# A change to a kernel

A Trainium2 kernel in raw Bass. Each change is traced through the code before it is run; then its result is given, and at the end why.

## The inputs

From the reference program:

~~~python
kernel_name = 'mk_adj_resnorm_d1_adj_r2_9d6381'
_drawn_inputs = setup_inputs
def setup_inputs(seed: int=0):
    np.random.seed(seed)
    _w = jnp.asarray
    def _rec_inputs():
        import jax
        import jax.numpy as jnp
        _gk = jax.random.key(seed)
        x = -0.0005207 + 1.001 * jax.random.normal(jax.random.fold_in(_gk, 1), (4096, 128), jnp.float32)
        _w = (1.0 + jnp.arange(4096, dtype=jnp.float32)) ** (-0.5)
        _w = _w / _w.mean()
        _pij = jnp.clip(0.000488281 * _w[:, None] * _w[None, :], 0.0, 1.0)
        _a = jax.random.uniform(jax.random.fold_in(_gk, 2), (4096, 4096)) < _pij
        _a = jnp.logical_or(_a, jnp.eye(4096, dtype=bool))
        _af = _a.astype(jnp.float32)
        _af = _af * jax.random.uniform(jax.random.fold_in(_gk, 3), (4096, 4096), jnp.float32, 0.05, 1)
        adj = _af
        return (x, adj)
    x, adj = _rec_inputs()
    def _L0_gnn_setup():
        import jax, jax.numpy as jnp
        import numpy as np
        N = 4096
        D = 128
        L = 3
        def _cxin_conv(x, a, eps, W, b):
            ax = a @ x
            h = ax + (1.0 + eps[0]) * ax
            for i in range(L):
                h = jax.nn.relu(h @ W[i].T + b[i])
            return h
        key = jax.random.key(seed)
        ks = jax.random.split(key, 8)
        s = 1.0 / np.sqrt(D)
        return {'x1': jax.random.normal(ks[0], (N, D), jnp.float32), 'x2': jax.random.normal(ks[1], (N, D), jnp.float32), 'G1': jax.random.uniform(ks[2], (N, N), jnp.float32), 'G2': jax.random.uniform(ks[3], (N, N), jnp.float32), 'eps1': jnp.zeros((1,), jnp.float32), 'eps2': jnp.zeros((1,), jnp.float32), 'W1': jax.random.normal(ks[4], (L, D, D), jnp.float32) * s, 'b1': jnp.zeros((L, D), jnp.float32), 'W2': jax.random.normal(ks[5], (L, D, D), jnp.float32) * s, 'b2': jnp.zeros((L, D), jnp.float32), 'Wm': jax.random.normal(ks[6], (D, 2 * D), jnp.float32) * (1.0 / np.sqrt(2 * D)), 'bm': jnp.zeros((D,), jnp.float32)}
    _L0_gnn_all = _L0_gnn_setup()
    _L0_gnn_in = {k: v for k, v in _L0_gnn_all.items() if k in ('x2', 'eps1', 'eps2', 'W1', 'b1', 'W2', 'b2', 'Wm', 'bm')}
    del _L0_gnn_all
    return {'x': x, 'adj': adj, 'L0_gnn_x2': _L0_gnn_in['x2'], 'L0_gnn_eps1': _L0_gnn_in['eps1'], 'L0_gnn_eps2': _L0_gnn_in['eps2'], 'L0_gnn_W1': _L0_gnn_in['W1'], 'L0_gnn_b1': _L0_gnn_in['b1'], 'L0_gnn_W2': _L0_gnn_in['W2'], 'L0_gnn_b2': _L0_gnn_in['b2'], 'L0_gnn_Wm': _L0_gnn_in['Wm'], 'L0_gnn_bm': _L0_gnn_in['bm']}
def setup_inputs(seed=0):
    import zlib
    import numpy as np
    out = dict(_drawn_inputs(seed))
    spreads = {'L0_gnn_b1': (0.0, 0.1), 'L0_gnn_b2': (0.0, 0.1), 'L0_gnn_bm': (0.0, 0.1)}
    factors = {}
    for name, (base, spread) in spreads.items():
        noise = np.random.default_rng([zlib.crc32(name.encode()), seed]).standard_normal(out[name].shape)
        drawn = base * np.exp(spread * noise) if base else spread * noise
        out[name] = jnp.asarray(drawn.astype(out[name].dtype))
    for name, factor in factors.items():
        out[name] = (out[name] * factor).astype(out[name].dtype)
    return out
~~~

## The kernel

This version passes the check below.

~~~python
from contextlib import ExitStack
import concourse.bass as bass
from concourse import mybir
ALU = mybir.AluOpType
ACT = mybir.ActivationFunctionType
F32 = mybir.dt.float32
F32R = mybir.dt.float32r
P = 128
N = 4096
D = 128
LAYERS = 3
T = N // P
COLS = 512
HALF = COLS // 2
CHUNKS = N // COLS
LAST = CHUNKS - 1
TILES = COLS // P
GSLOTS = 2
GROUPS = T // GSLOTS
GCOLS = GSLOTS * COLS
RING = 8
LOADS = 4
XSLOTS = 4
XPIECES = T // XSLOTS
XCOLS = XSLOTS * D
XPG = XSLOTS // GSLOTS
EPS = 1e-5
NW = 2 * LAYERS + 2
STAGES = LAYERS + 1
LAGS = [3] * GROUPS
FIRST_LAGS = [0] * 13 + [1, 2, 3]
LAST_LAGS = [3] * 12 + [4, 5, 6, 6]
BY_SLOT = 3
NORM_STEP = 13
EARLY = (4, 2, 0)
WARM = 9
FILL = (3, 0, 2)
TAIL = ([(0, 0, None), (0, 1, None), (0, 2, None), (1, 0, 0), (1, 0, 1), (0, 3, None)]
        + [(1, n, half) for n in range(1, STAGES) for half in range(2)])
def columns(half):
    return slice(0, COLS) if half is None else slice(half * HALF, (half + 1) * HALF)
def tiles_of(half):
    cols = columns(half)
    return slice(cols.start // P, cols.stop // P)
def count(m, per_chunk, n, half):
    return m * per_chunk + (n + 1 if half is None else 2 * n + half + 1)
def build(nc, x1, x2, adj, wts, bias, eps, bm, out):
    with ExitStack() as ctx:
        def sb(name, shape, dt=F32):
            return ctx.enter_context(nc.sbuf_tensor(name, shape, dt))
        def pb(name):
            return ctx.enter_context(nc.psum_tensor(name, [P, COLS], F32))
        def sem(name):
            return ctx.enter_context(nc.semaphore(name))
        x1_sb = sb("x1_sb", [P, T * D])
        x2_in = sb("x2_in", [P, 2, XCOLS])
        x_hi = sb("x_hi", [P, 2, T * D], F32R)
        x_lo = sb("x_lo", [P, 2, T * D], F32R)
        a_in = sb("a_in", [P, LOADS, GCOLS])
        a_hi = sb("a_hi", [P, RING, GCOLS], F32R)
        a_lo = sb("a_lo", [P, RING, GCOLS], F32R)
        w_in = sb("w_in", [P, NW, D])
        w_hi = sb("w_hi", [P, NW, D], F32R)
        w_lo = sb("w_lo", [P, NW, D], F32R)
        bias_sb = sb("bias_sb", [P, 2 * LAYERS])
        eps_sb = sb("eps_sb", [P, 2])
        gain = sb("gain", [P, 2])
        bm_sb = sb("bm_sb", [P, 1])
        ident = sb("ident", [P, P])
        ln_eps = sb("ln_eps", [P, 1])
        zeros = sb("zeros", [P, COLS], F32R)
        h = sb("h", [P, 2, COLS])
        h_hi = sb("h_hi", [P, 2, COLS], F32R)
        h_lo = sb("h_lo", [P, 2, COLS], F32R)
        merged_sb = sb("merged_sb", [P, COLS])
        y = sb("y", [P, COLS])
        stats = sb("stats", [P, TILES, 6])
        mv = sb("mv", [P, TILES, 2])
        std = sb("std", [P, TILES])
        rstd = sb("rstd", [P, TILES])
        normed = sb("normed", [P, COLS])
        acc = [pb(f"acc{b}") for b in range(2)]
        mlp = [pb(f"mlp{b}") for b in range(2)]
        merged = pb("merged")
        turned = pb("turned")
        spare = pb("spare")
        mlp2_half = [mlp[1], spare]
        merged_half = [merged, mlp[0]]
        turned_half = [turned, acc[0]]
        a_loaded = [sem(f"a_loaded{s}") for s in range(LOADS)]
        first_loaded = [sem(f"first_loaded{g}") for g in range(BY_SLOT)]
        x_loaded = [[sem(f"x{b + 1}_loaded{s}") for s in range(2)] for b in range(2)]
        w_loaded = sem("w_loaded")
        small_loaded = sem("small_loaded")
        first_hi_ready = sem("first_hi_ready")
        first_lo_ready = sem("first_lo_ready")
        a_hi_ready = sem("a_hi_ready")
        a_lo_ready = sem("a_lo_ready")
        x_hi_ready = sem("x_hi_ready")
        x_lo_ready = sem("x_lo_ready")
        w_hi_ready = sem("w_hi_ready")
        w_lo_ready = sem("w_lo_ready")
        zeros_ready = sem("zeros_ready")
        gain_ready = sem("gain_ready")
        ln_eps_ready = sem("ln_eps_ready")
        ident_zero = sem("ident_zero")
        ident_ready = sem("ident_ready")
        acc1_done = sem("acc1_done")
        group_used = sem("group_used")
        layer_done = [sem(f"layer_done{b}") for b in range(2)]
        h_ready = [sem(f"h_ready{b}") for b in range(2)]
        h_hi_ready = [sem(f"h_hi_ready{b}") for b in range(2)]
        h_lo_ready = [sem(f"h_lo_ready{b}") for b in range(2)]
        merge_done = sem("merge_done")
        merged_ready = sem("merged_ready")
        turn_done = sem("turn_done")
        y_ready = sem("y_ready")
        stats_ready = sem("stats_ready")
        var_ready = sem("var_ready")
        std_ready = sem("std_ready")
        rstd_ready = sem("rstd_ready")
        norm_ready = sem("norm_ready")
        stored = sem("stored")
        normed_free = sem("normed_free")
        last_stored = sem("last_stored")
        adj_rows = adj.rearrange("c g p n -> (c g p) n")
        x_pieces = [x.rearrange("(p j t) d -> j p (t d)", p=P, j=XPIECES) for x in (x1, x2)]
        out_chunks = out.rearrange("(p c t) d -> p c (t d)", p=P, c=CHUNKS)
        block = ctx.enter_context(nc.Block())
        @block.sync
        def _(sp):
            def load_group(c, g):
                if isinstance(c, int) and c == 0:
                    if g >= LOADS:
                        sp.wait_ge(a_lo_ready, g - LOADS + 1)
                else:
                    sp.wait_ge(a_lo_ready, c * GROUPS + (g - LOADS + 1))
                sp.dma_start(a_in[:, g % LOADS, :],
                             adj_rows[bass.ds((c * GROUPS + g) * P, P), :]).then_inc(a_loaded[g % LOADS], 16)
            def load_x(j, b):
                if j >= 2:
                    sp.wait_ge(x_lo_ready, 2 * (j - 2) + b + 1)
                dst = x1_sb[:, j * XCOLS:(j + 1) * XCOLS] if b == 0 else x2_in[:, j % 2, :]
                sp.dma_start(dst, x_pieces[b][j]).then_inc(x_loaded[b][j % 2], 16)
            load_x(0, 0)
            for g in range(GROUPS):
                if g < BY_SLOT:
                    for u, loaded in ((0, first_loaded[g]), (1, a_loaded[g])):
                        cols = slice(u * COLS, (u + 1) * COLS)
                        sp.dma_start(a_in[:, g, cols], adj_rows[g * P:(g + 1) * P, cols]).then_inc(loaded, 16)
                else:
                    load_group(0, g)
                if g == 0:
                    load_x(0, 1)
                if (g + 1) % XPG == 0 and (g + 1) // XPG < XPIECES:
                    load_x((g + 1) // XPG, 0)
                    load_x((g + 1) // XPG, 1)
                if g == 12:
                    sp.dma_start(w_in[:, :, :], wts).then_inc(w_loaded, 16)
            with sp.Fori(1, CHUNKS) as c:
                for g in range(GROUPS):
                    load_group(c, g)
            for half in range(2):
                sp.wait_ge(norm_ready, LAST * TILES + tiles_of(half).stop)
                sp.dma_start(out_chunks[:, LAST, columns(half)], normed[:, columns(half)]).then_inc(last_stored, 16)
            sp.wait_ge(last_stored, 32)
        @block.gpsimd
        def _(pool):
            pool.dma_start(bias_sb[:, :], bias).then_inc(small_loaded, 16)
            pool.dma_start(eps_sb[:, :], eps.to_broadcast([P, 2])).then_inc(small_loaded, 16)
            pool.dma_start(bm_sb[:, :], bm).then_inc(small_loaded, 16)
            nc.gpsimd.memset(ln_eps[:, :], EPS).then_inc(ln_eps_ready, 1)
            nc.gpsimd.memset(ident[:, :], 0.0).then_inc(ident_zero, 1)
            pool.wait_ge(ident_zero, 1)
            nc.gpsimd.affine_select(out=ident[:, :], in_=ident[:, :], compare_op=ALU.not_equal, fill=1.0,
                                    base=0, pattern=[[-1, P]], channel_multiplier=1).then_inc(ident_ready, 1)
            pool.sem_inc(normed_free, 1)
            with pool.Fori(0, LAST) as m:
                pool.wait_ge(norm_ready, (m + 1) * TILES)
                pool.dma_start(out_chunks[:, bass.ds(m, 1), :], normed[:, :]).then_inc(stored, 16)
                pool.wait_ge(stored, (m + 1) * 16)
                pool.sem_inc(normed_free, 1)
        @block.tensor
        def _(pe):
            def accumulate(b, c, g):
                first = isinstance(c, int) and c == 0
                if first:
                    if b == 0 and g >= BY_SLOT:
                        pe.wait_ge(a_lo_ready, g + 1)
                    if g % XPG == 0:
                        pe.wait_ge(x_lo_ready, 2 * (g // XPG) + b + 1)
                else:
                    if b == 0 and g % 2 == 0:
                        pe.wait_ge(a_lo_ready, c * GROUPS + g + 2)
                    if g == 0:
                        pe.wait_ge(h_ready[b], (c - 1) * STAGES + 1)
                s = g % RING
                for u in range(GSLOTS):
                    t = g * GSLOTS + u
                    if first and b == 0 and g < BY_SLOT:
                        pe.wait_ge(a_lo_ready if u else first_lo_ready, g + 1)
                    xh = x_hi[:, b, t * D:(t + 1) * D]
                    xl = x_lo[:, b, t * D:(t + 1) * D]
                    ah = a_hi[:, s, u * COLS:(u + 1) * COLS]
                    al = a_lo[:, s, u * COLS:(u + 1) * COLS]
                    nc.tensor.matmul(acc[b][:, :], xh, ah, start=(t == 0), stop=False)
                    nc.tensor.matmul(acc[b][:, :], xh, al, start=False, stop=False)
                    last = nc.tensor.matmul(acc[b][:, :], xl, ah, start=False, stop=(t == T - 1))
                return last
            def weigh(bank, k, b, start, stop, half=None):
                cols = columns(half)
                hh, hl, o = h_hi[:, b, cols], h_lo[:, b, cols], bank[:, cols]
                nc.tensor.matmul(o, w_hi[:, k, :], hh, start=start, stop=False)
                nc.tensor.matmul(o, w_hi[:, k, :], hl, start=False, stop=False)
                return nc.tensor.matmul(o, w_lo[:, k, :], hh, start=False, stop=stop)
            def layer(b, m, l, half=None):
                pe.wait_ge(h_lo_ready[b], count(m, STAGES, l, half))
                bank = mlp[b] if half is None else mlp2_half[half]
                weigh(bank, b * LAYERS + l, b, True, True, half).then_inc(layer_done[b], 1)
            def merge(b, m, half=None):
                pe.wait_ge(h_lo_ready[b], count(m, STAGES, LAYERS, half if b else None))
                bank = merged if half is None else merged_half[half]
                last = weigh(bank, 2 * LAYERS + b, b, b == 0, b == 1, half)
                if b == 1:
                    last.then_inc(merge_done, 1)
            def turn(m, half=None):
                pe.wait_ge(merged_ready, count(m, 1, 0, half))
                bank = turned if half is None else turned_half[half]
                cols = columns(half)
                for j in range(cols.start, cols.stop, P):
                    last = nc.tensor.transpose(bank[:, j:j + P], merged_sb[:, j:j + P], ident[:, :])
                last.then_inc(turn_done, 1)
            def mlp_step(m, s):
                if 2 <= s < 2 + 2 * LAYERS:
                    layer((s - 2) % 2, m, (s - 2) // 2)
                if s == 9:
                    merge(0, m)
                    merge(1, m)
                if s == 11:
                    turn(m)
            def chunk(c, m, lags, after=lambda left: None):
                behind = 0
                for s in range(GROUPS):
                    last = accumulate(0, c, s)
                    if s == GROUPS - 1:
                        last.then_inc(acc1_done, 1)
                    while behind <= s - lags[s]:
                        accumulate(1, c, behind).then_inc(group_used, 1)
                        behind += 1
                    if m is not None:
                        mlp_step(m, s)
                for g in range(behind, GROUPS):
                    accumulate(1, c, g).then_inc(group_used, 1)
                    after(GROUPS - 1 - g)
            def early_layers(left):
                if left in EARLY:
                    layer(0, LAST, EARLY.index(left))
            def keep_warm(bank, times):
                for _ in range(times):
                    nc.tensor.matmul(bank[:, :], zeros[:, 0:P], zeros[:, :], start=True, stop=True)
            pe.wait_ge(zeros_ready, 1)
            keep_warm(spare, WARM)
            chunk(0, None, FIRST_LAGS)
            pe.wait_ge(w_lo_ready, 1)
            pe.wait_ge(ident_ready, 1)
            with pe.Fori(1, LAST) as c:
                chunk(c, c - 1, LAGS)
            chunk(LAST, LAST - 1, LAST_LAGS, early_layers)
            for l in range(LAYERS):
                if l == LAYERS - 1:
                    merge(0, LAST, 0)
                    merge(0, LAST, 1)
                for half in range(2):
                    layer(1, LAST, l, half)
                keep_warm(acc[1], FILL[l])
            for half in range(2):
                merge(1, LAST, half)
            for half in range(2):
                turn(LAST, half)
        @block.scalar
        def _(act):
            def x_high(j, b):
                act.wait_ge(x_loaded[b][j % 2], 16 * (j // 2 + 1))
                src = x1_sb[:, j * XCOLS:(j + 1) * XCOLS] if b == 0 else x2_in[:, j % 2, :]
                nc.scalar.copy(x_hi[:, b, j * XCOLS:(j + 1) * XCOLS], src).then_inc(x_hi_ready, 1)
            def a_high(c, g):
                s = g % RING
                if isinstance(c, int) and c == 0 and g < BY_SLOT:
                    for u, loaded, ready in ((0, first_loaded[g], first_hi_ready), (1, a_loaded[g], a_hi_ready)):
                        cols = slice(u * COLS, (u + 1) * COLS)
                        act.wait_ge(loaded, 16)
                        nc.scalar.copy(a_hi[:, s, cols], a_in[:, g, cols]).then_inc(ready, 1)
                    return
                act.wait_ge(a_loaded[g % LOADS], c * (16 * GROUPS // LOADS) + 16 * (g // LOADS + 1))
                if not (isinstance(c, int) and c == 0) or g >= RING:
                    act.wait_ge(group_used, c * GROUPS + (g - RING + 1))
                nc.scalar.copy(a_hi[:, s, :], a_in[:, g % LOADS, :]).then_inc(a_hi_ready, 1)
            def take_acc(b, m, half=None):
                if b == 0:
                    act.wait_ge(acc1_done, m + 1)
                else:
                    act.wait_ge(group_used, (m + 1) * GROUPS)
                cols = columns(half)
                nc.scalar.activation(h[:, b, cols], acc[b][:, cols], ACT.Copy,
                                     scale=gain[:, b:b + 1]).then_inc(h_ready[b], 1)
            def take_layer(b, m, l, half=None):
                act.wait_ge(layer_done[b], count(m, LAYERS, l, half))
                k = b * LAYERS + l
                cols = columns(half)
                bank = mlp[b] if half is None else mlp2_half[half]
                nc.scalar.activation(h[:, b, cols], bank[:, cols], ACT.Relu,
                                     bias=bias_sb[:, k:k + 1]).then_inc(h_ready[b], 1)
            def take_merged(m, half=None):
                act.wait_ge(merge_done, count(m, 1, 0, half))
                cols = columns(half)
                bank = merged if half is None else merged_half[half]
                nc.scalar.activation(merged_sb[:, cols], bank[:, cols], ACT.Identity,
                                     bias=bm_sb[:, 0:1]).then_inc(merged_ready, 1)
            def deviation(m, half=None):
                tiles = tiles_of(half)
                act.wait_ge(var_ready, m * TILES + tiles.stop)
                nc.scalar.activation(std[:, tiles], mv[:, tiles, 1], ACT.Sqrt,
                                     bias=ln_eps[:, 0:1]).then_inc(std_ready, 1)
            def mlp_step(m, g):
                if g == 1:
                    take_acc(0, m)
                if g == 3:
                    take_acc(1, m)
                if 4 <= g < 4 + 2 * LAYERS:
                    take_layer((g - 4) % 2, m, (g - 4) // 2)
                if g == 11:
                    take_merged(m)
                if g == NORM_STEP + 2:
                    deviation(m)
            for g in range(GROUPS):
                if g % XPG == 0:
                    x_high(g // XPG, 0)
                a_high(0, g)
                if g % XPG == 0:
                    x_high(g // XPG, 1)
                if g == 14:
                    act.wait_ge(w_loaded, 16)
                    nc.scalar.copy(w_hi[:, :, :], w_in[:, :, :]).then_inc(w_hi_ready, 1)
            act.wait_ge(ln_eps_ready, 1)
            act.wait_ge(gain_ready, 1)
            with act.Fori(1, LAST) as c:
                for g in range(GROUPS):
                    a_high(c, g)
                    mlp_step(c - 1, g)
            for g in range(GROUPS):
                a_high(LAST, g)
                if g < NORM_STEP:
                    mlp_step(LAST - 1, g)
            for b, n, half in TAIL:
                if (b, n) == (0, 2):
                    deviation(LAST - 1)
                if n == 0:
                    take_acc(b, LAST, half)
                else:
                    take_layer(b, LAST, n - 1, half)
            for half in range(2):
                take_merged(LAST, half)
            for half in range(2):
                deviation(LAST, half)
        @block.vector
        def _(dve):
            def x_low(j, b):
                dve.wait_ge(x_hi_ready, 2 * j + b + 1)
                cols = slice(j * XCOLS, (j + 1) * XCOLS)
                src = x1_sb[:, cols] if b == 0 else x2_in[:, j % 2, :]
                nc.vector.tensor_tensor(x_lo[:, b, cols], src, x_hi[:, b, cols].bitcast(F32),
                                        ALU.subtract).then_inc(x_lo_ready, 1)
            def a_low(c, g):
                s = g % RING
                if isinstance(c, int) and c == 0 and g < BY_SLOT:
                    for u, hi, ready in ((0, first_hi_ready, first_lo_ready), (1, a_hi_ready, a_lo_ready)):
                        cols = slice(u * COLS, (u + 1) * COLS)
                        dve.wait_ge(hi, g + 1)
                        nc.vector.tensor_tensor(a_lo[:, s, cols], a_in[:, g, cols], a_hi[:, s, cols].bitcast(F32),
                                                ALU.subtract).then_inc(ready, 1)
                    return
                dve.wait_ge(a_hi_ready, c * GROUPS + g + 1)
                nc.vector.tensor_tensor(a_lo[:, s, :], a_in[:, g % LOADS, :], a_hi[:, s, :].bitcast(F32),
                                        ALU.subtract).then_inc(a_lo_ready, 1)
            def split_h(b, m, n, half=None):
                cols = columns(half)
                done = count(m, STAGES, n, half)
                dve.wait_ge(h_ready[b], done)
                nc.vector.tensor_copy(h_hi[:, b, cols], h[:, b, cols]).then_inc(h_hi_ready[b], 1)
                dve.wait_ge(h_hi_ready[b], done)
                nc.vector.tensor_tensor(h_lo[:, b, cols], h[:, b, cols], h_hi[:, b, cols].bitcast(F32),
                                        ALU.subtract).then_inc(h_lo_ready[b], 1)
            def statistics(m, half=None):
                cols, tiles = columns(half), tiles_of(half)
                dve.wait_ge(turn_done, count(m, 1, 0, half))
                bank = turned if half is None else turned_half[half]
                x = x1_sb[:, bass.ds(m * COLS + cols.start, cols.stop - cols.start)]
                nc.vector.tensor_tensor(y[:, cols], bank[:, cols], x, ALU.add).then_inc(y_ready, 1)
                dve.wait_ge(y_ready, count(m, 1, 0, half))
                for j in range(tiles.start, tiles.stop):
                    nc.vector.bn_stats(stats[:, j, :], y[:, j * D:(j + 1) * D]).then_inc(stats_ready, 1)
                dve.wait_ge(stats_ready, m * TILES + tiles.stop)
            def variances(m, half=None):
                tiles = tiles_of(half)
                for j in range(tiles.start, tiles.stop):
                    nc.vector.bn_aggr(mv[:, j, :], stats[:, j, :]).then_inc(var_ready, 1)
            def normalise(m, half=None):
                tiles = tiles_of(half)
                dve.wait_ge(std_ready, count(m, 1, 0, half))
                nc.vector.reciprocal(rstd[:, tiles], std[:, tiles]).then_inc(rstd_ready, 1)
                dve.wait_ge(rstd_ready, count(m, 1, 0, half))
                if half != 1:
                    dve.wait_ge(normed_free, m + 1)
                for j in range(tiles.start, tiles.stop):
                    nc.vector.tensor_scalar(normed[:, j * D:(j + 1) * D], y[:, j * D:(j + 1) * D],
                                            mv[:, j, 0:1], rstd[:, j:j + 1], ALU.subtract,
                                            ALU.mult).then_inc(norm_ready, 1)
            def mlp_step(m, g):
                if g == 1:
                    split_h(0, m, 0)
                if g == 3:
                    split_h(1, m, 0)
                if 4 <= g < 4 + 2 * LAYERS:
                    split_h((g - 4) % 2, m, (g - 4) // 2 + 1)
                if g == NORM_STEP:
                    statistics(m)
                if g == NORM_STEP + 1:
                    variances(m)
                if g == NORM_STEP + 2:
                    normalise(m)
            nc.vector.memset(zeros[:, :].bitcast(F32), 0.0).then_inc(zeros_ready, 1)
            for g in range(GROUPS):
                if g % XPG == 0:
                    x_low(g // XPG, 0)
                a_low(0, g)
                if g % XPG == 0:
                    x_low(g // XPG, 1)
                if g == 6:
                    dve.wait_ge(small_loaded, 48)
                    nc.vector.tensor_scalar(gain[:, :], eps_sb[:, :], 1.0, 1.0, ALU.add,
                                            ALU.add).then_inc(gain_ready, 1)
                if g == 15:
                    dve.wait_ge(w_hi_ready, 1)
                    nc.vector.tensor_tensor(w_lo[:, :, :], w_in[:, :, :], w_hi[:, :, :].bitcast(F32),
                                            ALU.subtract).then_inc(w_lo_ready, 1)
            with dve.Fori(1, LAST) as c:
                for g in range(GROUPS):
                    a_low(c, g)
                    mlp_step(c - 1, g)
            for g in range(GROUPS):
                a_low(LAST, g)
                if g < NORM_STEP:
                    mlp_step(LAST - 1, g)
            for b, n, half in TAIL:
                if (b, n) == (0, 1):
                    statistics(LAST - 1)
                    variances(LAST - 1)
                if (b, n) == (0, 2):
                    normalise(LAST - 1)
                split_h(b, LAST, n, half)
            for half in range(2):
                statistics(LAST, half)
                variances(LAST, half)
            for half in range(2):
                normalise(LAST, half)
def kernel(x, adj, L0_gnn_x2, L0_gnn_eps1, L0_gnn_eps2, L0_gnn_W1, L0_gnn_b1, L0_gnn_W2, L0_gnn_b2,
           L0_gnn_Wm, L0_gnn_bm):
    import numpy as np
    import concourse.bacc as bacc
    from concourse.bass_utils import run_bass_kernel_spmd
    f = np.ascontiguousarray
    a = np.asarray(adj).reshape(P, CHUNKS, TILES, P, GROUPS, GSLOTS)
    a = f(a.transpose(1, 4, 3, 5, 2, 0)).reshape(CHUNKS, GROUPS, P, GCOLS)
    w1, w2, wm = np.asarray(L0_gnn_W1), np.asarray(L0_gnn_W2), np.asarray(L0_gnn_Wm)
    w = f(np.concatenate([w1, w2, wm.reshape(D, 2, D).transpose(1, 0, 2)]).transpose(2, 0, 1))
    b = f(np.concatenate([np.asarray(L0_gnn_b1), np.asarray(L0_gnn_b2)]).T)
    e = np.concatenate([np.asarray(L0_gnn_eps1), np.asarray(L0_gnn_eps2)]).reshape(1, 2)
    arrays = {"x1": f(x), "x2": f(L0_gnn_x2), "adj_t": a, "wts": w, "bias": b, "eps": f(e),
              "bm": f(L0_gnn_bm).reshape(D, 1)}
    nc = bacc.Bacc("TRN2", target_bir_lowering=False, num_devices=1)
    ins = [nc.dram_tensor(k, v.shape, mybir.dt.from_np(v.dtype), kind="ExternalInput").ap()
           for k, v in arrays.items()]
    out = nc.dram_tensor("out", (N, D), F32, kind="ExternalOutput").ap()
    build(nc, *ins, out)
    r = run_bass_kernel_spmd(nc, [arrays], core_ids=[0])
    return r.results[0]["out"]
~~~

## The check

Each version is built for the chip and then run in the instruction-level simulator with its race detector on. The run must end, and the outputs must be finite and agree with the reference within bounds. A version can fail by a data race, a semaphore race, a deadlock, NaN or inf, wrong values, a read of memory that it has not written, or a refusal by the build. The simulator fills memory that was never written with NaN and refuses most reads of bytes that still belong to an earlier tile. The race detector takes semaphore waits and drains, with what follows from them, as order. Queue order serves between TensorE's matmuls and transposes, except in the row-tile case below; on another engine it does not order a compute instruction's write after an earlier compute instruction's read, whatever the distance. It also counts as data races, when nothing orders them, two engines on one PSUM bank and 32-partition quadrant, reads included; two matmuls from different row tiles of one tiling mode into one bank and quadrant; and two Pool instructions in which different Q7 cores both read or both write the same 16 partitions, the cores being counted from each operand's start partition. A wait on an engine's compute instruction covers its earlier compute instructions. Most reads of SBUF or PSUM bytes last written under another tensor's name are refused, padding included.

## Change 1, to the kernel above

~~~diff
--- before.py
+++ after.py
@@ -34,7 +34,7 @@
 NORM_STEP = 13
 EARLY = (4, 2, 0)
 WARM = 9
-FILL = (3, 0, 2)
+FILL = (2, 0, 2)
 TAIL = ([(0, 0, None), (0, 1, None), (0, 2, None), (1, 0, 0), (1, 0, 1), (0, 3, None)]
         + [(1, n, half) for n in range(1, STAGES) for half in range(2)])
 def columns(half):
@@ -44,7 +44,7 @@
     return slice(cols.start // P, cols.stop // P)
 def count(m, per_chunk, n, half):
     return m * per_chunk + (n + 1 if half is None else 2 * n + half + 1)
-def build(nc, x1, x2, adj, wts, bias, eps, bm, out):
+def build(nc, x1, x2, adj, wts, bias, bias2_row, eps, bm, out):
     with ExitStack() as ctx:
         def sb(name, shape, dt=F32):
             return ctx.enter_context(nc.sbuf_tensor(name, shape, dt))
@@ -63,6 +63,10 @@
         w_hi = sb("w_hi", [P, NW, D], F32R)
         w_lo = sb("w_lo", [P, NW, D], F32R)
         bias_sb = sb("bias_sb", [P, 2 * LAYERS])
+        row_in = sb("row_in", [1, LAYERS * D])
+        row_hi = sb("row_hi", [1, LAYERS * D], F32R)
+        row_lo = sb("row_lo", [1, LAYERS * D], F32R)
+        ones = sb("ones", [1, HALF], F32R)
         eps_sb = sb("eps_sb", [P, 2])
         gain = sb("gain", [P, 2])
         bm_sb = sb("bm_sb", [P, 1])
@@ -78,13 +82,16 @@
         mv = sb("mv", [P, TILES, 2])
         std = sb("std", [P, TILES])
         rstd = sb("rstd", [P, TILES])
+        var_rstd = sb("var_rstd", [P, TILES])
+        half_square = sb("half_square", [P, TILES])
+        scale = sb("scale", [P, TILES])
         normed = sb("normed", [P, COLS])
         acc = [pb(f"acc{b}") for b in range(2)]
         mlp = [pb(f"mlp{b}") for b in range(2)]
         merged = pb("merged")
         turned = pb("turned")
         spare = pb("spare")
-        mlp2_half = [mlp[1], spare]
+        mlp2_half = [[mlp[1], spare], [acc[1], acc[0]], [mlp[1], spare]]
         merged_half = [merged, mlp[0]]
         turned_half = [turned, acc[0]]
         a_loaded = [sem(f"a_loaded{s}") for s in range(LOADS)]
@@ -100,7 +107,10 @@
         x_lo_ready = sem("x_lo_ready")
         w_hi_ready = sem("w_hi_ready")
         w_lo_ready = sem("w_lo_ready")
+        row_hi_ready = sem("row_hi_ready")
+        row_lo_ready = sem("row_lo_ready")
         zeros_ready = sem("zeros_ready")
+        ones_ready = sem("ones_ready")
         gain_ready = sem("gain_ready")
         ln_eps_ready = sem("ln_eps_ready")
         ident_zero = sem("ident_zero")
@@ -111,6 +121,7 @@
         h_ready = [sem(f"h_ready{b}") for b in range(2)]
         h_hi_ready = [sem(f"h_hi_ready{b}") for b in range(2)]
         h_lo_ready = [sem(f"h_lo_ready{b}") for b in range(2)]
+        half_hi_ready = sem("half_hi_ready")
         merge_done = sem("merge_done")
         merged_ready = sem("merged_ready")
         turn_done = sem("turn_done")
@@ -119,6 +130,7 @@
         var_ready = sem("var_ready")
         std_ready = sem("std_ready")
         rstd_ready = sem("rstd_ready")
+        refined = sem("refined")
         norm_ready = sem("norm_ready")
         stored = sem("stored")
         normed_free = sem("normed_free")
@@ -169,6 +181,7 @@
             pool.dma_start(bias_sb[:, :], bias).then_inc(small_loaded, 16)
             pool.dma_start(eps_sb[:, :], eps.to_broadcast([P, 2])).then_inc(small_loaded, 16)
             pool.dma_start(bm_sb[:, :], bm).then_inc(small_loaded, 16)
+            pool.dma_start(row_in[:, :], bias2_row).then_inc(small_loaded, 16)
             nc.gpsimd.memset(ln_eps[:, :], EPS).then_inc(ln_eps_ready, 1)
             nc.gpsimd.memset(ident[:, :], 0.0).then_inc(ident_zero, 1)
             pool.wait_ge(ident_zero, 1)
@@ -215,8 +228,13 @@
                 return nc.tensor.matmul(o, w_lo[:, k, :], hh, start=False, stop=stop)
             def layer(b, m, l, half=None):
                 pe.wait_ge(h_lo_ready[b], count(m, STAGES, l, half))
-                bank = mlp[b] if half is None else mlp2_half[half]
-                weigh(bank, b * LAYERS + l, b, True, True, half).then_inc(layer_done[b], 1)
+                bank = mlp[b] if half is None else mlp2_half[l][half]
+                weigh(bank, b * LAYERS + l, b, half is None, True, half).then_inc(layer_done[b], 1)
+            def bias_first(l, half):
+                bank = mlp2_half[l][half]
+                for n, row in enumerate((row_hi, row_lo)):
+                    nc.tensor.matmul(bank[:, columns(half)], row[:, l * D:(l + 1) * D], ones[:, :],
+                                     start=(n == 0), stop=False)
             def merge(b, m, half=None):
                 pe.wait_ge(h_lo_ready[b], count(m, STAGES, LAYERS, half if b else None))
                 bank = merged if half is None else merged_half[half]
@@ -263,16 +281,28 @@
             chunk(0, None, FIRST_LAGS)
             pe.wait_ge(w_lo_ready, 1)
             pe.wait_ge(ident_ready, 1)
+            pe.wait_ge(row_lo_ready, 1)
+            pe.wait_ge(ones_ready, 1)
             with pe.Fori(1, LAST) as c:
                 chunk(c, c - 1, LAGS)
             chunk(LAST, LAST - 1, LAST_LAGS, early_layers)
-            for l in range(LAYERS):
-                if l == LAYERS - 1:
-                    merge(0, LAST, 0)
-                    merge(0, LAST, 1)
-                for half in range(2):
-                    layer(1, LAST, l, half)
-                keep_warm(acc[1], FILL[l])
+            bias_first(0, 0)
+            bias_first(0, 1)
+            layer(1, LAST, 0, 0)
+            layer(1, LAST, 0, 1)
+            bias_first(1, 0)
+            bias_first(1, 1)
+            keep_warm(turned, FILL[0])
+            layer(1, LAST, 1, 0)
+            bias_first(2, 0)
+            layer(1, LAST, 1, 1)
+            bias_first(2, 1)
+            merge(0, LAST, 0)
+            merge(0, LAST, 1)
+            keep_warm(turned, FILL[1])
+            layer(1, LAST, 2, 0)
+            layer(1, LAST, 2, 1)
+            keep_warm(turned, FILL[2])
             for half in range(2):
                 merge(1, LAST, half)
             for half in range(2):
@@ -301,15 +331,19 @@
                 else:
                     act.wait_ge(group_used, (m + 1) * GROUPS)
                 cols = columns(half)
-                nc.scalar.activation(h[:, b, cols], acc[b][:, cols], ACT.Copy,
-                                     scale=gain[:, b:b + 1]).then_inc(h_ready[b], 1)
+                dst, ready = (h, h_ready[b]) if half is None else (h_hi, half_hi_ready)
+                nc.scalar.activation(dst[:, b, cols], acc[b][:, cols], ACT.Copy,
+                                     scale=gain[:, b:b + 1]).then_inc(ready, 1)
             def take_layer(b, m, l, half=None):
                 act.wait_ge(layer_done[b], count(m, LAYERS, l, half))
-                k = b * LAYERS + l
-                cols = columns(half)
-                bank = mlp[b] if half is None else mlp2_half[half]
-                nc.scalar.activation(h[:, b, cols], bank[:, cols], ACT.Relu,
-                                     bias=bias_sb[:, k:k + 1]).then_inc(h_ready[b], 1)
+                if half is None:
+                    k = b * LAYERS + l
+                    nc.scalar.activation(h[:, b, :], mlp[b][:, :], ACT.Relu,
+                                         bias=bias_sb[:, k:k + 1]).then_inc(h_ready[b], 1)
+                else:
+                    cols = columns(half)
+                    nc.scalar.activation(h_hi[:, b, cols], mlp2_half[l][half][:, cols],
+                                         ACT.Relu).then_inc(half_hi_ready, 1)
             def take_merged(m, half=None):
                 act.wait_ge(merge_done, count(m, 1, 0, half))
                 cols = columns(half)
@@ -341,8 +375,9 @@
                 if g == 14:
                     act.wait_ge(w_loaded, 16)
                     nc.scalar.copy(w_hi[:, :, :], w_in[:, :, :]).then_inc(w_hi_ready, 1)
+                    act.wait_ge(gain_ready, 1)
+                    nc.scalar.copy(row_hi[:, :], row_in[:, :]).then_inc(row_hi_ready, 1)
             act.wait_ge(ln_eps_ready, 1)
-            act.wait_ge(gain_ready, 1)
             with act.Fori(1, LAST) as c:
                 for g in range(GROUPS):
                     a_high(c, g)
@@ -382,14 +417,23 @@
                 dve.wait_ge(a_hi_ready, c * GROUPS + g + 1)
                 nc.vector.tensor_tensor(a_lo[:, s, :], a_in[:, g % LOADS, :], a_hi[:, s, :].bitcast(F32),
                                         ALU.subtract).then_inc(a_lo_ready, 1)
-            def split_h(b, m, n, half=None):
+            def split_h(b, m, n):
+                done = count(m, STAGES, n, None)
+                dve.wait_ge(h_ready[b], done)
+                nc.vector.tensor_copy(h_hi[:, b, :], h[:, b, :]).then_inc(h_hi_ready[b], 1)
+                dve.wait_ge(h_hi_ready[b], done)
+                nc.vector.tensor_tensor(h_lo[:, b, :], h[:, b, :], h_hi[:, b, :].bitcast(F32),
+                                        ALU.subtract).then_inc(h_lo_ready[b], 1)
+            def low_half(n, half):
                 cols = columns(half)
-                done = count(m, STAGES, n, half)
-                dve.wait_ge(h_ready[b], done)
-                nc.vector.tensor_copy(h_hi[:, b, cols], h[:, b, cols]).then_inc(h_hi_ready[b], 1)
-                dve.wait_ge(h_hi_ready[b], done)
-                nc.vector.tensor_tensor(h_lo[:, b, cols], h[:, b, cols], h_hi[:, b, cols].bitcast(F32),
-                                        ALU.subtract).then_inc(h_lo_ready[b], 1)
+                dve.wait_ge(half_hi_ready, 2 if n == 0 else 2 * n + half + 1)
+                if n == 0:
+                    bank, scalar, op = acc[1], gain[:, 1:2], ALU.mult
+                else:
+                    bank, scalar, op = mlp2_half[n - 1][half], 0.0, ALU.max
+                nc.vector.scalar_tensor_tensor(out=h_lo[:, 1, cols], in0=bank[:, cols], scalar=scalar,
+                                               in1=h_hi[:, 1, cols].bitcast(F32), op0=op,
+                                               op1=ALU.subtract).then_inc(h_lo_ready[1], 1)
             def statistics(m, half=None):
                 cols, tiles = columns(half), tiles_of(half)
                 dve.wait_ge(turn_done, count(m, 1, 0, half))
@@ -409,11 +453,21 @@
                 dve.wait_ge(std_ready, count(m, 1, 0, half))
                 nc.vector.reciprocal(rstd[:, tiles], std[:, tiles]).then_inc(rstd_ready, 1)
                 dve.wait_ge(rstd_ready, count(m, 1, 0, half))
+                r = rstd[:, tiles]
+                nc.vector.scalar_tensor_tensor(out=var_rstd[:, tiles], in0=mv[:, tiles, 1], scalar=EPS, in1=r,
+                                               op0=ALU.add, op1=ALU.mult).then_inc(refined, 1)
+                dve.wait_ge(refined, (m + (half or 0)) * 3 + 1)
+                nc.vector.scalar_tensor_tensor(out=half_square[:, tiles], in0=var_rstd[:, tiles], scalar=-0.5,
+                                               in1=r, op0=ALU.mult, op1=ALU.mult).then_inc(refined, 1)
+                dve.wait_ge(refined, (m + (half or 0)) * 3 + 2)
+                nc.vector.scalar_tensor_tensor(out=scale[:, tiles], in0=half_square[:, tiles], scalar=1.5,
+                                               in1=r, op0=ALU.add, op1=ALU.mult).then_inc(refined, 1)
+                dve.wait_ge(refined, (m + (half or 0)) * 3 + 3)
                 if half != 1:
                     dve.wait_ge(normed_free, m + 1)
                 for j in range(tiles.start, tiles.stop):
                     nc.vector.tensor_scalar(normed[:, j * D:(j + 1) * D], y[:, j * D:(j + 1) * D],
-                                            mv[:, j, 0:1], rstd[:, j:j + 1], ALU.subtract,
+                                            mv[:, j, 0:1], scale[:, j:j + 1], ALU.subtract,
                                             ALU.mult).then_inc(norm_ready, 1)
             def mlp_step(m, g):
                 if g == 1:
@@ -429,6 +483,7 @@
                 if g == NORM_STEP + 2:
                     normalise(m)
             nc.vector.memset(zeros[:, :].bitcast(F32), 0.0).then_inc(zeros_ready, 1)
+            nc.vector.memset(ones[:, :].bitcast(F32), 1.0).then_inc(ones_ready, 1)
             for g in range(GROUPS):
                 if g % XPG == 0:
                     x_low(g // XPG, 0)
@@ -436,13 +491,16 @@
                 if g % XPG == 0:
                     x_low(g // XPG, 1)
                 if g == 6:
-                    dve.wait_ge(small_loaded, 48)
+                    dve.wait_ge(small_loaded, 64)
                     nc.vector.tensor_scalar(gain[:, :], eps_sb[:, :], 1.0, 1.0, ALU.add,
                                             ALU.add).then_inc(gain_ready, 1)
                 if g == 15:
                     dve.wait_ge(w_hi_ready, 1)
                     nc.vector.tensor_tensor(w_lo[:, :, :], w_in[:, :, :], w_hi[:, :, :].bitcast(F32),
                                             ALU.subtract).then_inc(w_lo_ready, 1)
+                    dve.wait_ge(row_hi_ready, 1)
+                    nc.vector.tensor_tensor(row_lo[:, :], row_in[:, :], row_hi[:, :].bitcast(F32),
+                                            ALU.subtract).then_inc(row_lo_ready, 1)
             with dve.Fori(1, LAST) as c:
                 for g in range(GROUPS):
                     a_low(c, g)
@@ -457,7 +515,10 @@
                     variances(LAST - 1)
                 if (b, n) == (0, 2):
                     normalise(LAST - 1)
-                split_h(b, LAST, n, half)
+                if half is None:
+                    split_h(b, LAST, n)
+                else:
+                    low_half(n, half)
             for half in range(2):
                 statistics(LAST, half)
                 variances(LAST, half)
@@ -475,7 +536,8 @@
     w = f(np.concatenate([w1, w2, wm.reshape(D, 2, D).transpose(1, 0, 2)]).transpose(2, 0, 1))
     b = f(np.concatenate([np.asarray(L0_gnn_b1), np.asarray(L0_gnn_b2)]).T)
     e = np.concatenate([np.asarray(L0_gnn_eps1), np.asarray(L0_gnn_eps2)]).reshape(1, 2)
-    arrays = {"x1": f(x), "x2": f(L0_gnn_x2), "adj_t": a, "wts": w, "bias": b, "eps": f(e),
+    arrays = {"x1": f(x), "x2": f(L0_gnn_x2), "adj_t": a, "wts": w, "bias": b,
+              "bias2_row": f(L0_gnn_b2).reshape(1, LAYERS * D), "eps": f(e),
               "bm": f(L0_gnn_bm).reshape(D, 1)}
     nc = bacc.Bacc("TRN2", target_bir_lowering=False, num_devices=1)
     ins = [nc.dram_tensor(k, v.shape, mybir.dt.from_np(v.dtype), kind="ExternalInput").ap()
~~~

### Trace

1. Hunks in order.
- `FILL` becomes (2, 0, 2).
- `build` gains `bias2_row`; new SBUF `row_in`, `row_hi`, `row_lo` [1, 384], `ones` [1, 256].
- New `var_rstd`, `half_square`, `scale`; `mlp2_half` becomes per layer: [mlp1, spare], [acc1, acc0], [mlp1, spare].
- New semaphores `row_hi_ready`, `row_lo_ready`, `ones_ready`, `half_hi_ready`, `refined`.
- Pool: a fourth DMA on `small_loaded`.
- PE `layer` uses `start=half is None`; new `bias_first` seeds the bank.
- PE tail unrolled; `keep_warm` moves from acc[1] to `turned`.
- ACT: half steps write `h_hi` directly and increment `half_hi_ready`; `row_hi` copy; `gain_ready` wait moved earlier.
- DVE: `low_half` reads PSUM; a Newton step in `normalise`; `ones` memset; `small_loaded` 64; `row_lo`.
- Host: `bias2_row` array.

2. Set-up. Four DMAs × 16 = 64, which the DVE wait matches. ACT reads `row_in` after `gain_ready`, which follows that wait. At g = 14 ACT waits for DVE's g = 6, which of ACT's work needs only earlier work, so there is no cycle. `row_lo` follows `row_hi_ready`; PE waits on `row_lo_ready` and `ones_ready`. The array order matches the new signature. SBUF growth is a few KiB.

3. Tail order. ACT and DVE both run TAIL: (0,0), (0,1), (0,2), (1,0,0), (1,0,1), (0,3), (1,1,0), (1,1,1), (1,2,0), (1,2,1), (1,3,0), (1,3,1). DVE inserts `statistics(6)`, `variances(6)` before (0,1) and `normalise(6)` before (0,2). LAST = 7.

4. Counts. `half_hi_ready`: 1, 2 from `take_acc(1, 7, half)`, then 3 to 8 from the layers. `low_half` waits 2, 2, 3, 4, 5, 6, 7, 8. `h_lo_ready[1]` stands at 28 after seven chunks; `low_half` brings 29 to 36. `layer(1,7,l,half)` waits 28 + 2l + half + 1 = 29 to 34, and `merge(1)` waits 35, 36. `layer_done[1]` waits are 21 + 2l + half + 1. All agree.

5. acc[1] read by two engines. Can `low_half(0, 0)` overlap ACT's second read of acc[1]? The Trainium skill, "PSUM — Partial Sum Buffer", states that two engines on one bank and quadrant collide, reads included. `2 if n == 0` holds DVE until both ACT reads have completed.

6. `bias_first(0, 0)` into mlp[1]. Last reader: ACT `take_layer(1, 6, 2)`. PE's `merge(1, 6)` waited for `h_lo_ready[1]` 28, which follows `h_ready[1]` 28. `spare` was touched only by PE so far. Both are ordered.

7. `bias_first(1, 0)` into acc[1]. PE has waited `h_lo_ready[1]` 30 in `layer(1,7,0,1)`, the completion of `low_half(0, 1)`, which covers both DVE reads and, through `half_hi_ready` 2, both ACT reads. `bias_first(1, 1)` into acc[0]: ACT's `take_acc(0, 7)` lies behind `h_lo_ready[0]` 29, awaited by early layer 0.

8. `keep_warm(turned, 2)`. Last reader: DVE `statistics(6)`. Its PSUM read is followed by `dve.wait_ge(y_ready, ...)` and precedes `split_h(0, 7, 1)`; early layer 1 waits `h_lo_ready[0]` 30 from that split. Later `turn(7, 0)` follows on PE, and `statistics(7, 0)` waits `turn_done` 8. In the tail `keep_warm` uses `start=True` on `turned` only, where no group is open.

9. `bias_first(2, 0)` into mlp[1]. Readers: ACT (1,1,0) and `low_half(1, 0)`, which gives `h_lo_ready[1]` 31. `layer(1,7,1,0)`, just ahead, waits 31. `bias_first(2, 1)` into `spare` follows the wait on 32, the completion of `low_half(1, 1)`. Neither write can meet a reader.

10. Other engines during PE writes. While ACT reads mlp[1] after layer (0,0), PE writes `spare`, acc[1], acc[0], `turned`. While ACT and DVE read acc[1] for (1,2,0), PE writes mlp[1], acc[0], `spare`, `merged`, mlp[0], `turned`. While `low_half(2, 1)` reads acc[0], PE may run layer (2,0) into mlp[1]. `turn(7, 1)` writes acc[0] after layer (2,1) waited 34. From (1,1,0) on, ACT and DVE on alternate halves use different banks.

11. `merge(0, 7, ·)` now precedes layer 2 by queue position only slightly earlier. It waits `h_lo_ready[0]` 32, from `split_h(0, 7, 3)`, after ACT's read of mlp[0]. That split lies before (1,1,0) on DVE, so no cycle forms. The open merge groups in `merged` and mlp[0] see no other `start=True`.

12. SBUF write-after-read on `h_hi[:, 1]`, `h_lo[:, 1]`. `take_acc(1, 7, half)` waits `group_used` 128, a PE instruction after `merge(1, 6)`. DVE's `split_h(1, 6, 3)` wrote and read `h_hi` before `h_lo_ready[1]` 28, which that merge awaited. ACT (1,n,half) waits `layer_done[1]` for the layer that read those columns, and that layer waited for the `low_half` that read them. DVE's `h_lo` write follows `half_hi_ready`, hence the same layer.

13. Accumulation bits. `bias_first` is K = 1, M = 128, N = 256: out[d, n] = row[l·128 + d] × 1. `start=True` clears the bank's bits on four quadrants and overwrites; the lo row and three `weigh` matmuls add. Each half has its own bank. The bias is b2[l], as `bias_sb` column 3 + l was.

14. Row tiles. The bias matmul has one row and could run as a 32-row tile, while `weigh` uses 128 rows into the same bank. Both start at partition 0. The check counts different row tiles of one tiling mode; both bias matmuls sit at row 0, and `weigh` is at row 0 too. Whether the build accepts a one-partition float32r operand, the Trainium skill does not say.

15. Values in `low_half`. `(acc × gain) − h_hi` and `max(bank, 0) − h_hi` rebuild what ACT rounded into `h_hi`. One PSUM input and one SBUF input; the pointer scalar `gain[:, 1:2]` starts at partition 0, as does `h_hi`. `gain` was written by DVE, which increments `gain_ready`, awaited by ACT before `half_hi_ready`.

16. `refined`. Three increments per call: m = 0 waits 1, 2, 3; m = 6 waits 19 to 21; (7, 0) waits 22 to 24; (7, 1) waits 25 to 27. Each wait names the last increment. The formula r(1.5 − 0.5(v + ε)r²) is the Newton step for the inverse root.

17. Write-after-read on DVE in `normalise`. `scale` in chunk m + 1 is overwritten after chunk m's `tensor_scalar` reads. Is there a wait? `statistics(m + 1)` has `dve.wait_ge(y_ready, ...)` on a later DVE instruction, which covers the earlier ones. `var_rstd` and `half_square` are covered by the `refined` waits. `bn_aggr` overwrites `mv` after the `stats_ready` wait. The new `mv` read follows `std_ready`, which follows `var_ready`. The last chunk's halves use tiles 0–1 and 2–3, disjoint.

18. Weighing. No unordered access, count mismatch or cycle was found. The riskiest new access is `bias_first(2, 0)` writing mlp[1] just after two engines read it, closed by `pe.wait_ge(h_lo_ready[b], count(m, STAGES, l, half))` at 31. The open risk is a build rule on the one-partition float32r matmul. The version is expected to pass.

Verdict before the run: it passes the check (chance of passing: 77 in 100).

### Result

The version passed the check.

## Why change 1 passed

A near version failed with a data race:

~~~text
PsumBankConflict: PSUM bank conflict (core 0): DVE READ(acc1) and the earlier Activation READ(acc1) both use PSUM bank 1, partitions 0-31, and nothing orders them: the earlier instruction is Activation instruction #224 and engine DVE is only synchronized with Activation instructions through #223.
Prior Instruction I-1449 : ACT Activation wait:S[group_used]>=128 out=[dt.float32r@h_hi_set+768:[[1024, 128], [1, 256]]] in=[dt.float32@acc1_set+256:[[512, 128], [1, 256]], 0, dt.float32@gain_set+1:[[2, 128], [1, 1]], 0] func=ActivationFunctionType.Copy  update:S[half_hi_ready]++1
[cut]
~~~

From that version to this one:

~~~diff
--- before.py
+++ after.py
@@ -427,5 +427,5 @@
             def low_half(n, half):
                 cols = columns(half)
-                dve.wait_ge(half_hi_ready, 2 * n + half + 1)
+                dve.wait_ge(half_hi_ready, 2 if n == 0 else 2 * n + half + 1)
                 if n == 0:
                     bank, scalar, op = acc[1], gain[:, 1:2], ALU.mult
~~~

The weakest place is `acc[1]` in the tail, which two engines now read. ScalarE reads its halves in `take_acc(1, LAST, half)`, raising `half_hi_ready` to 1 and 2. VectorE reads the same bank in `low_half(0, half)`. The deciding rule stands in the check and in the Trainium skill, "PSUM — Partial Sum Buffer": two engines on one bank and quadrant collide, even when both read and the columns are disjoint. The message agrees.

`dve.wait_ge(half_hi_ready, 2 if n == 0 else 2 * n + half + 1)` holds both VectorE reads until ScalarE's second read has completed. The near version waited `2 * n + half + 1`, which is 1 for n = 0, half = 0. Its message names I-1449, ScalarE's #224, reading `acc1_set+256` after `group_used>=128`: the second half. VectorE was synchronized only through #223, likely the first half, so the other party is likely `low_half(0, 0)`; that line is cut.

For n ≥ 1 the waits 3 to 8 suffice, because `mlp2_half[n - 1]` puts the halves in different banks. Before the change no guard was needed: `split_h` read `h` in SBUF. On the chip: not run.

The trace in hindsight. The forecast was right. Step 5 decided it, closing the two-engine read of `acc[1]` with `2 if n == 0`. Step 18 ranked `bias_first(2, 0)` as riskiest, while the near version failed on step 5's access.

Step 11 is false in "only slightly earlier": `merge(0, LAST, ·)` sits after layer 1 and before layer 2 in both versions, and `FILL[1]` is 0. For that same zero, step 10 is false in listing `turned` among the writes while `acc[1]` is read for (1,2,0): `keep_warm(turned, FILL[1])` issues nothing there, which harms no conclusion. The counts of steps 4, 6 to 9 and 16 recount correctly.

Step 14 left open whether the build accepts a one-partition float32r operand, and step 2 formed no SBUF total. The result settles both for the build and simulator: the one-partition float32r matmul was accepted, no row-tile conflict was reported, and the space sufficed.

To carry over. When a change makes a second engine read a PSUM tile directly, check that its wait covers the first engine's last access to the whole bank, not just to the same columns. A per-half count is enough where the halves lie in different banks.
